# A change to a kernel

A Trainium2 kernel in Tile for eight cores. Each change is traced through the code before it is run; then its result is given, and at the end why.

## The inputs

From the reference program:

~~~python
kernel_name = 'mk_xattn_ffn_d1_seqx_r4_a0ad05'
~~~

The reference program's inputs, by name, type and shape, before any split over the cores:

~~~text
x: bfloat16 [4, 1024, 256]
ctx_1024: bfloat16 [4, 77, 256]
L0_xattn_Wq: bfloat16 [256, 256]
L0_xattn_Wkv: bfloat16 [256, 512]
L0_xattn_Wout: bfloat16 [256, 256]
L0_xattn_bout: bfloat16 [256]
L0_ffn_w_fc: bfloat16 [1024, 256]
L0_ffn_b_fc: bfloat16 [1024]
L0_ffn_w_proj: bfloat16 [256, 1024]
L0_ffn_b_proj: bfloat16 [256]
~~~

## The kernel

This version passes the check below. Parts that the changes do not touch are left out, as marked.

~~~python
import concourse.bass as bass
from concourse import mybir
F32 = mybir.dt.float32
BF = mybir.dt.bfloat16
F16 = mybir.dt.float16
I32 = mybir.dt.int32
ALU = mybir.AluOpType
ACTF = mybir.ActivationFunctionType
AX = mybir.AxisListType
N_CTX = 77
EPS = 1e-5
TINY = 2.0 ** -126
LOGIT_BOUND = 60.0
EARLY = 2
BIAS1 = {'v1': 88, 'v3': -11, 'flag': 50, 'stat3': 26, 'post2': 49, 'v00': 117, 'stat2': 32, 'vc': 37, '': 37, 'x0': 31, 'v0': 62, 'fc1': 96, 'unit': 26, 'fc0': -8, 'sq': 42, 'sums': -22, 'v2': 140, 'head1': 31, 'head3': 13, 'post1': 15, 'weights': 47, 'head2': 42, 'gelu': -6, 'post0': 44}
BIAS2 = {'sums': 40, 'ffn0': 36, 'last': 57, 'ffn2': 24, 'unit': 34, 'ffn1': 28}
NEG = -1e30
def input_shard_spec():
    batch = ("core_a", "core_b")
    every = ("core_a", "core_b", "hbm")
    return {
        "x": (batch, None, None),
        "ctx_1024": (batch, None, None),
        "L0_ffn_w_fc": (every, None),
        "L0_ffn_w_proj": (None, every),
    }
class Op:
    def __init__(self, eng, dur, fn, deps, key, alloc, free):
        self.eng, self.dur, self.fn, self.deps, self.key = eng, dur, fn, list(deps), key
        self.alloc, self.free, self.start, self.after = alloc, free, None, None
class Graph:
    SLOTS = {"m": 3, "s": 2, "o": 1, "p": 4, "pp": 2}
    LOOKAHEAD = 0.12
    def __init__(self):
        self.ops, self.tag = [], ""
    def add(self, eng, dur, fn, deps=(), key=0.0, alloc=None, free=None):
        op = Op(eng, dur, fn, [d for d in deps if d is not None], key, alloc, free)
        op.tag = self.tag
        self.ops.append(op)
        return op
    def chain(self, parts, deps, key, alloc=None):
        a = None
        for dur, fn in parts:
            a = self.add("PE", dur, fn, [*deps, a] if a is None else [a], key, alloc)
            alloc = None
        return a
    def emit_plain(self):
        for op in self.ops:
            op.fn()
    def rank(self, hints, bias):
        after = {id(op): [] for op in self.ops}
        for op in self.ops:
            for d in [*op.deps, op.after]:
                if d is not None and id(d) in after:
                    after[id(d)].append(op)
        for a, b in hints:
            after[id(a)].append(b)
        tail = {}
        def walk(op):
            if id(op) not in tail:
                tail[id(op)] = op.dur + max((walk(n) + (0.2 if n.eng != op.eng else 0.0) for n in after[id(op)]), default=0.0)
            return tail[id(op)]
        for op in self.ops:
            op.key = -walk(op) - bias.get(op.tag, 0.0)
    def emit(self, busy=None, held=None, filler=None):
# ... lines 66 to 70 left out
        todo = list(self.ops)
        own = {"ACT": 0.1, "DVE": 0.13, "POOL": 0.1}
        order = []
        while todo:
# ... lines 75 to 102 left out
        order.sort(key=lambda op: op.start)
# ... lines 104 to 115 left out
def kernel(tc, ins, outs):
# ... lines 117 to 120 left out
    GROUPS = [list(range(8))]
    vec, act, pool, pe, sync = nc.vector, nc.scalar, nc.gpsimd, nc.tensor, nc.sync
    consts = tc.tile_pool(name="consts", bufs=1)
    work = tc.tile_pool(name="work", bufs=3)
    pbuf = tc.tile_pool(name="pbuf", bufs=4)
    psS = tc.tile_pool(name="psS", bufs=2, space=bass.MemoryType.PSUM)
    psO = tc.tile_pool(name="psO", bufs=1, space=bass.MemoryType.PSUM)
    psM = tc.tile_pool(name="psM", bufs=3, space=bass.MemoryType.PSUM)
    with consts as cp, work as wp, pbuf as pp, psS as sp, psO as op_, psM as mp:
        def ctile(shape, dt, name):
            return cp.tile(shape, dt, name=name)
        def stile():
            return sp.tile([128, 2, 512], F32, name="s")
# ... lines 134 to 168 left out
        wk0 = ctile([128, 2, 16, 32], BF, "wk0")
# ... lines 170 to 175 left out
        kT = ctile([128, 4, 9 * 128], BF, "kT")
        xT = ctile([128, 2, 8 * 128], F16, "xT")
        cT = ctile([128, 2, 128], BF, "cT")
# ... lines 179 to 182 left out
        NPART = 2
        ppart = [ctile([128, 16, 128], BF, f"ppart{i}") for i in range(NPART)]
        zind = ctile([128, 92], BF, "zind")
        pm = ctile([128, 65], BF, "pm")
# ... lines 187 to 201 left out
        flag = ctile([1, 1], I32, "flag")
        pscr = [ctile([128, 8, 128], BF, f"pscr{i}") for i in range(2)]
        xTv = xT[:].rearrange("p k (t m two) -> p k t m two", t=8, two=2)
        def rstd_act(dst, var, bias):
            act.activation(dst, var, ACTF.Ln, bias=bias)
            act.activation(dst, dst, ACTF.Exp, scale=-0.5)
        def stats(t0, t1):
            st = wp.tile([128, 8, 6], F32, name="st1")
            for t in range(t0, t1):
                vec.bn_stats(st[:, t, :], xk[:, t, :])
            for t in range(t0, t1):
                vec.bn_aggr(mv1[:, t, :], st[:, t, :])
        def trans_x(ps, t):
            for k in range(2):
                for i in range(2):
                    pe.matmul(ps[:, k, 128 * i:128 * i + 128], xk[:, t + i, 128 * k:128 * k + 128], diag[:, t + i, :],
                              start=k == 0 and i == 0, stop=k == 1 and i == 1, skip_group_check=True)
        def x_evac(ps, t, k0, k1):
            vec.tensor_scalar(xT[:, k0:k1, 128 * t:128 * t + 256], ps[:, k0:k1], 60000.0, -60000.0, ALU.min, ALU.max)
        def center(ps, src):
            for k in range(2):
                for kk in range(2):
                    pe.matmul(ps[:, k, :], (Cd if k == kk else Co)[:], src(kk), start=kk == 0, stop=kk == 1)
        def mk_diag(t0, t1):
            for t in range(t0, t1):
                vec.tensor_scalar_mul(diag[:, t, :], ident[:], scl[:, t:t + 1])
        def k_evac(eng, ps, g, t):
            eng(kT[:, g:g + 2, 128 * (t + 1):128 * (t + 3)], ps)
        def q_mm(ps, c, g):
            for k in range(2):
                pe.matmul(ps, wqp[:, k, 4 * g:4 * g + 4, :], xTv[:, k, 2 * c:2 * c + 2, :, bass.ds(par_pe, 1)],
                          start=k == 0, stop=k == 1)
        def k_mm(ps, g, t):
            for k in range(2):
                pe.matmul(ps, wkp[:, k, 4 * g:4 * g + 4, :], xT[:, k, 128 * t:128 * t + 256], start=k == 0, stop=k == 1)
        def v_mm(ps, s):
            for k in range(2):
                if s == 0:
                    pe.matmul(ps, cT[:, k, :], wk_d[:, k, 256:512], start=k == 0, stop=k == 1)
                else:
                    pe.matmul(ps, xT[:, k, 128 * (s - 1):128 * s], wvc[:, k, :], start=k == 0, stop=k == 1)
        def v_evac(ps, s0, s1):
            act.copy(vaug[:, s0:s1, :, 0:16], ps.rearrange("p s (h d) -> p s h d", h=16))
        def scatter_q(c, engs):
            qv = qz[c][:].rearrange("p (g hh) q -> p g hh q", hh=4)
            for hh in range(4):
                if engs[hh]:
                    engs[hh](qv[32 * hh:32 * hh + 32, :, hh, :], qT[32 * hh:32 * hh + 32, c, :, :])
        def units(c):
            slots = {0: ["p", 1, 0], 3: ["p", 7, 0, 1, 2, 3, 4, 5, 6]}.get(c) or list(range(2 * c + 2)) + ["p"]
            if c == 0:
                slots = [1, "p", 0]
            r = []
            for s in slots:
                if s == "p":
                    r.append((c, "part", 0, 2 * c + 2))
                else:
                    r += [(c, "full", gp, s) for gp in range(2)]
            return r
        def do_s(u, ps):
            c, kind, gp, s = u
            for b in range(2):
                if kind == "full":
                    g = 2 * gp + b
                    pe.matmul(ps[:, b, :], kT[:, g, 128 * s:128 * s + 128], qz[c][:, 4 * g:4 * g + 4, :], start=True, stop=True)
                else:
                    for i in range(2):
                        g = 2 * b + i
                        pe.matmul(ps[:, b, 256 * i:256 * i + 256], kT[:, g, 128 * s:128 * s + 128],
                                  qz[c][:, 4 * g:4 * g + 4, 64:128], start=i == 0, stop=i == 1, skip_group_check=True)
        npart = [0]
        def do_exp(u, ps, pt=None):
            c, kind, gp, s = u
            if kind == "part":
                pt = ppart[npart[0] % NPART]
                npart[0] += 1
                act.activation(pt[:, :, 64:128], ps[:].rearrange("p b (h q) -> p (b h) q", h=8), ACTF.Exp, scale=0.25)
            else:
                if pt is None:
                    pt = pp.tile([128, 8, 128], BF, name="p")
                act.activation(pt[:].rearrange("p h q -> p (h q)"), ps[:].rearrange("p b n -> p (b n)"), ACTF.Exp, scale=0.25)
            return pt
        def do_mask(u, pt):
            c, kind, gp, s = u
            if kind == "part":
                vec.tensor_mul(pt[:, :, 64:128], pt[:, :, 64:128], mask[:])
            elif s == 2 * c + 1:
                vec.tensor_mul(pt[:, :, 0:64], pt[:, :, 0:64], mask[:, 0:8, :])
        def do_pv(u, pt, O, first):
            c, kind, gp, s = u
            rows = N_CTX if s == 0 else 128
            nh, h0 = (16, 0) if kind == "part" else (8, 8 * gp)
            for i in range(nh):
                pe.matmul(O[:, h0 + i, :], pt[0:rows, i, :], vaug[0:rows, s, h0 + i, :], start=first and i == 0,
                          stop=kind == "part", skip_group_check=True)
        def quant_max(src, nblk, tag):
            am = wp.tile([128, nblk], F32, name=f"{tag}_am")
            m = wp.tile([128, nblk], BF, name=f"{tag}_m")
            vec.tensor_reduce(am[:], src.rearrange("p (b i) -> p b i", i=32), AX.X, ALU.max, apply_absolute_value=True)
            vec.tensor_single_scalar(am[:].bitcast(I32), am[:].bitcast(I32), 0x7F800000, ALU.bitwise_and)
            vec.tensor_scalar(m[:], am[:], TINY, 24.0, ALU.max, ALU.mult)
            return m[:].unsqueeze(2).broadcast_to([128, nblk, 32])
        def blk(ap):
            return ap.rearrange("p (b i) -> p b i", i=32)
        def quant_free(src, dst, nblk, tag):
            m = quant_max(src, nblk, tag)
            vec.tensor_tensor(blk(dst), blk(src), m, ALU.add)
            vec.tensor_tensor(blk(dst), blk(dst), m, ALU.subtract)
        def mtile(shape, dt):
            return mp.tile(shape, dt, name="m")
        T = {}
        def put(name, tile):
            T[name] = tile
            return tile
        def b_head(G, tp, key, kl, rst, qz_ready, sc_eng):
            t, c = 2 * tp, tp
            n = f"h{tp}"
            vc, pc = vec.tensor_copy, pool.tensor_copy
            bank = "o" if tp == 1 else "m"
            dg = G.add("DVE", 0.33, lambda: mk_diag(t, t + 2), [rst], key) if tp > 1 else None
            o = G.add("PE", 0.27, lambda: trans_x(put(n + "x", (op_ if tp == 1 else mp).tile([128, 2, 256], F32, name=bank)), t),
                      [dg], key=key, alloc=bank)
            ex = G.add("DVE", 0.6, lambda: x_evac(T[n + "x"], t, 0, 2), [o], key, free=bank)
            def qmm(g):
                if g == 0:
                    put(n + "q", mtile([128, 4, 128], F32))
                for i in range(g, g + 2):
                    q_mm(T[n + "q"][:, i, :], c, i)
            qm = G.chain([(0.28, lambda g=g: qmm(g)) for g in (0, 2)], [ex], kl, "m")
            qe = G.add("DVE", 0.6, lambda: vc(qT[:, c], T[n + "q"][:]), [qm], kl, free="m")
            if sc_eng == "DVE":
                sc = [G.add("DVE", 0.8, lambda: scatter_q(c, [vc] * 4), [qe, qz_ready], kl)]
            else:
                sc = [G.add("DVE", 0.4, lambda: scatter_q(c, [vc, vc, None, None]), [qe, qz_ready], kl),
                      G.add("POOL", 1.1, lambda: scatter_q(c, [None, None, pc, pc]), [qe, qz_ready], kl)]
            ke = []
            for gp in range(2):
                def kmm(b, gp=gp):
                    if b == 0:
                        put(f"{n}k{gp}", mtile([128, 2, 256], F32))
                    k_mm(T[f"{n}k{gp}"][:, b, :], 2 * gp + b, t)
                km = G.chain([(0.27, lambda b=b, kmm=kmm: kmm(b)) for b in range(2)], [ex], kl, "m")
                ke.append(G.add("DVE", 0.6, lambda gp=gp: k_evac(vc, T[f"{n}k{gp}"][:], 2 * gp, t), [km], kl, free="m"))
            return ex, ke, sc, qe
        def b_v(G, t, key, deps):
            n = f"v{t}"
            def mm(i):
                if i == 0:
                    put(n, mtile([128, 2, 256], F32))
                v_mm(T[n][:, i, :], t + 1 + i)
            o = G.chain([(0.27, lambda i=i: mm(i)) for i in range(2)], deps, key, "m")
            return G.add("ACT", 0.48, lambda: v_evac(T[n][:], t + 1, t + 3), [o], key, free="m")
        def b_post(G, c, key, deps, okey, split=None):
            n = f"p{c}"
            halves = split or [(0, 16, deps)]
            def o1(h0, h1):
                if h0 == 0:
                    put(n + "rs", wp.tile([128, 16], F32, name="rs"))
                    put(n + "at", wp.tile([128, 16, 16], BF, name="at"))
                vec.reciprocal(T[n + "rs"][:, h0:h1], Os[c][:, h0:h1, 16])
            def o2(h0, h1):
                vec.tensor_mul(T[n + "at"][:, h0:h1], Os[c][:, h0:h1, 0:16],
                               T[n + "rs"][:, h0:h1].unsqueeze(2).broadcast_to([128, h1 - h0, 16]))
            def o3():
                tp = put(n + "t", mtile([128, 2, 128], BF))
                atf = T[n + "at"][:].rearrange("p h d -> p (h d)")
                for k in range(2):
                    pe.transpose(tp[:, k, :], atf[:, 128 * k:128 * k + 128], ident[:])
            def o4():
                vec.tensor_copy(put(n + "aT", wp.tile([128, 2, 128], BF, name="aT"))[:], T[n + "t"][:])
            def o5():
                yp = put(n + "y", mtile([128, 256], F32))
                for k in range(2):
                    pe.matmul(yp[:], T[n + "aT"][:, k, :], wo[:, k, :], start=k == 0, stop=k == 1)
            def o6():
                vec.tensor_add(put(n + "x", wp.tile([128, 256], F32, name="x1"))[:], T[n + "y"][:], xb[:, c, :])
            def o7():
                pool.tensor_add(x1b[:, c, :], T[n + "x"][:], bp_b[:])
            def o8():
                vec.bn_stats(put(n + "st", wp.tile([128, 6], F32, name="st2"))[:], T[n + "x"][:])
            def o9():
                vec.bn_aggr(put(n + "mv", wp.tile([128, 2], F32, name="mv2"))[:], T[n + "st"][:])
            def o10():
                y2 = put(n + "r", wp.tile([128, 1], F32, name="y2"))
                pool.tensor_scalar_add(y2[:], T[n + "mv"][:, 1:2], EPS)
                pool.tensor_tensor(y2[:], y2[:], half_t[:], ALU.pow)
            def o11():
                xn2 = put(n + "xn", wp.tile([128, 256], F32, name="xn2"))
                vec.tensor_scalar(xn2[:], T[n + "x"][:], T[n + "mv"][:, 0:1], T[n + "r"][:], ALU.subtract, ALU.mult)
            def o13():
                put(n + "q", wp.tile([128, 256], BF, name="t2"))
            def o14():
                tp = put(n + "u", mtile([128, 2, 128], BF))
                for k in range(2):
                    pe.transpose(tp[:, k, :], T[n + "q"][:, 128 * k:128 * k + 128], ident[:])
            def o15():
                vec.tensor_copy(xqT[:, :, 128 * c:128 * c + 128], T[n + "u"][:])
            done = []
            for h0, h1, d in halves:
                a = G.add("DVE", 0.1, lambda h0=h0, h1=h1: o1(h0, h1), d, okey)
                done.append(G.add("DVE", 0.07 + (h1 - h0) / 60, lambda h0=h0, h1=h1: o2(h0, h1), [a], okey, free="o" if h1 == 16 else None))
            B[f"free_o{c}"] = done[-1]
            a = G.add("PE", 0.14, o3, done, key, alloc="m")
            a = G.add("DVE", 0.2, o4, [a], key, free="m")
            a = G.add("PE", 0.27, o5, [a], key, alloc="m")
            a = G.add("DVE", 0.34, o6, [a, B.get(f"xb{c}")], key, free="m")
            B[f"x1b{c}"] = G.add("POOL", 0.63, o7, [a], key + 2)
            a = G.add("DVE", 0.34, o8, [a], key)
            a = G.add("DVE", 0.08, o9, [a], key)
            a = G.add("POOL", 0.7, o10, [a], key)
            a = G.add("DVE", 0.33, o11, [a], key)
            mo, a = b_quant(G, n + "z", lambda: T[n + "xn"][:], lambda: T[n + "q"][:], 8, key, [a], "DVE",
                            (lambda: pm[:, 0:64].rearrange("p (two b) -> p two b", two=2)[:, :, 0:8], lambda: pm[:, 0:8]) if split else
                            (lambda: cached([128, 8], BF, n + "zm")[:], lambda: cache[n + "zm"][:]), pre=o13, sub=not split)
            a = G.add("PE", 0.14, o14, [a], key, alloc="m")
            a = G.add("DVE", 0.2, o15, [a], key, free="m")
            return [a, b_turn(G, n + "mT", pm, pmT, 65, key, [mo], "ACT")] if split else [a]
        cache = {}
        def cached(shape, dt, name):
            if name not in cache:
                cache[name] = ctile(shape, dt, name)
            return cache[name]
        def b_quant(G, n, src, dst, nblk, key, deps, add_eng, m, pre=None, sub=False):
            w = nblk * 32
            fill, use = m
            def mb():
                return use().unsqueeze(2).broadcast_to([128, nblk, 32])
            def q1():
                if pre:
                    pre()
                vec.tensor_reduce(cached([128, nblk], F32, n + "am")[:], blk(src()), AX.X, ALU.max, apply_absolute_value=True)
            def q2():
                am = cache[n + "am"][:].bitcast(I32)
                vec.tensor_single_scalar(am, am, 0x7F800000, ALU.bitwise_and)
            def q3():
                o = fill()
                am = cache[n + "am"][:]
                if len(o.shape) == 3:
                    am = am.unsqueeze(1).broadcast_to(list(o.shape))
                vec.tensor_scalar(o, am, TINY, 24.0, ALU.max, ALU.mult)
            def q4():
                (vec if add_eng == "DVE" else pool).tensor_tensor(blk(dst()), blk(src()), mb(), ALU.add)
            a = G.add("DVE", 0.07 + w / 960, q1, deps, key)
            a = G.add("DVE", 0.08, q2, [a], key)
            b = a = G.add("DVE", 0.08, q3, [a], key)
            a = G.add(add_eng, 0.07 + w / 960 if add_eng == "DVE" else 0.05 + w / 485, q4, [a], key)
            if sub:
                a = G.add("DVE", 0.07 + w / 960, lambda: vec.tensor_tensor(blk(dst()), blk(dst()), mb(), ALU.subtract), [a], key)
            return b, a
        def b_turn(G, n, src, dst, rows, key, deps, eng="DVE"):
            def tr():
                pe.transpose(put(n, mtile([rows, 128], BF))[:], src[:], ident[:])
            o = G.add("PE", 0.1, tr, deps, key, alloc="m")
            return G.add(eng, 0.2, lambda: (vec.tensor_copy if eng == "DVE" else act.copy)(dst[:], T[n][:]), [o], key, free="m")
        def b_fc(G, c, key, deps):
            r = []
            for hf in range(2):
                def mm(i, hf=hf):
                    if i == 1:
                        put(f"f{c}{hf}", mtile([128, 512], F32))
                    fc_mm(T[f"f{c}{hf}"][:], c, hf, i, i == 1)
                def ev(hf=hf):
                    hs = slice(512 * hf, 512 * hf + 512)
                    vec.tensor_tensor(hb[:, c, hs], T[f"f{c}{hf}"][:], bfc_b[:, hs], ALU.add)
                o = G.chain([(0.27, lambda i=i, mm=mm: mm(i)) for i in (1, 2)], deps, key, "m")
                r.append(G.add("DVE", 0.6, ev, [o], key, free="m"))
            return r
        def b_weights(G, key):
            srcs = (lambda: wfc_d[:], lambda: wpj_d[:].rearrange("p a k -> p (a k)"))
            qs = []
            for i in range(2):
                qs.append(b_quant(G, f"w{i}", srcs[i], lambda i=i: T[f"wq{i}"][:], 8, key, (), "POOL",
                                  (lambda i=i: cached([128, 8], BF, f"wm{i}")[:], lambda i=i: cache[f"wm{i}"][:]),
                                  pre=lambda i=i: put(f"wq{i}", wp.tile([128, 256], BF, name=f"wq{i}")), sub=True)[1])
            def tr():
                ps = put("wt", mtile([128, 4, 128], BF))
                for k in range(2):
                    pe.transpose(ps[:, k, :], T["wq0"][:, 128 * k:128 * k + 128], ident[:])
                    pe.transpose(ps[:, 2 + k, :], T["wq1"][:, 128 * k:128 * k + 128], ident[:])
            def ev():
                vec.tensor_copy(put("wm", ctile([128, 512], BF, "wmine"))[:], T["wt"][:].rearrange("p a n -> p (a n)"))
            def comm():
                with tc.collective(replica_groups=GROUPS, shared_outs=[wT[:]], sems=1) as cc:
                    cc.remote_dma_broadcast_einops(wT[:], T["wm"][:], remote_sem=cc.sems[0], repeat="R p f -> S p R f")
                    cc.wait_inc(cc.sems[0], 16, acquire=[wT[:]])
# ... lines 487 to 490 left out
        def neg_hi(dst, ps):
            vec.tensor_scalar_mul(dst[0:64], ps, -1.0)
        def neg_lo(dst, ps):
            vec.scalar_tensor_tensor(dst[32:64], ps[32:64], -1.0, dst[32:64], ALU.mult, ALU.subtract)
        def b_sums_fc(G, key):
            for hf in range(2):
                def mm(k, hf=hf):
                    if k == 0:
                        put(f"bs{hf}", mtile([64, 512], F32))
                    pe.matmul(T[f"bs{hf}"][:], zind[:, 28 - 4 * k:92 - 4 * k], wT[:, 4 * hf:4 * hf + 4, 128 * k:128 * k + 128],
                              start=k == 0, stop=k == 1)
                sl = slice(512 * hf, 512 * hf + 512)
                a = G.chain([(0.27, lambda k=k, mm=mm: mm(k)) for k in range(2)], (), key, "m")
                a = G.add("DVE", 0.6, lambda hf=hf, sl=sl: neg_hi(Bfc[:, sl], T[f"bs{hf}"][:]), [a], key)
                B[f"Bfc{hf}"] = G.add("DVE", 0.6, lambda hf=hf, sl=sl: neg_lo(Bfc[:, sl], T[f"bs{hf}"][:]), [a], key, free="m")
        def b_sums_pj(G, key, deps):
            def mp_(r0):
                if r0 == 0:
                    put("bsp", mtile([64, 256], F32))
                for r in (r0, r0 + 1):
                    pe.matmul(T["bsp"][:], zind[:, 28 - 4 * r:92 - 4 * r], wT[:, r, 256:512], start=r == 0, stop=r == 7)
            a = G.chain([(0.27, lambda r=r: mp_(r)) for r in range(0, 8, 2)], deps, key, "m")
            a = G.add("DVE", 0.34, lambda: neg_hi(Bpj[:], T["bsp"][:]), [a], key)
            B["Bpj"] = G.add("DVE", 0.34, lambda: neg_lo(Bpj[:], T["bsp"][:]), [a], key, free="m")
        def fc_mm(ps, c, hf, i, first=False):
            if i == 0:
                pe.matmul(ps, pmT[:], Bfc[:, 512 * hf:512 * hf + 512], start=True, stop=False)
            else:
                pe.matmul(ps, xqT[:, i - 1, 128 * c:128 * c + 128], wT[:, 4 * hf:4 * hf + 4, 128 * (i - 1):128 * i],
                          start=first, stop=i == 2)
        def trans_h(ps, c, j0, j1):
            for j in range(j0, j1):
                pe.transpose(ps[:, j - j0, :], hq[:, c, 128 * j:128 * j + 128], ident[:])
        def proj_mm(ps, c, j0, j1):
            for j in range(j0, j1):
                pe.matmul(ps[:], hqT[:, c, j, :], wT[:, j, 256:512], start=False, stop=j == 7)
        def gather(c):
            with tc.collective(replica_groups=GROUPS, shared_outs=[eo[c][:]], sems=1) as cc:
                cc.remote_dma_broadcast_einops(eo[c][:], ob[:, c, :], remote_sem=cc.sems[0], repeat="R p f -> S p R f")
                cc.wait_inc(cc.sems[0], 16, acquire=[eo[c][:]])
            sync.dma_start(out=out[:, 256 * c:256 * c + 256, :].rearrange("b (p two) d -> p b two d", two=2),
                           in_=eo[c][:].rearrange("p (b two) d -> p b two d", two=2))
        def b_ffn2(G, c, key, deps, tail=False):
            tr, mos = [], []
            for hf in range(2):
# ... lines 536 to 541 left out
                o = G.add("PE", 0.27, lambda hf=hf: trans_h(put(f"t{c}{hf}", mtile([128, 4, 128], BF)), c, 4 * hf, 4 * hf + 4),
                          [q], key, alloc="m")
                def ev(j0, j1, fn, hf=hf):
                    return lambda: fn(hqT[:, c, 4 * hf + j0:4 * hf + j1], T[f"t{c}{hf}"][:, j0:j1])
                if not tail:
                    tr.append([G.add("ACT", 0.48, ev(0, 4, act.copy), [o], key, free="m") if c >= EARLY else
                               G.add("DVE", 0.34, ev(0, 4, vec.tensor_copy), [o], key, free="m")])
                else:
                    tr.append([G.add("ACT", 0.3, ev(0, 2, act.copy), [o], key),
                               G.add("DVE", 0.2, ev(2, 4, vec.tensor_copy), [o], key, free="m")])
            mo = b_turn(G, f"gmT{c}", gm[c], gmT[c], 64, key, mos, "ACT" if c >= EARLY else "DVE")
            def corr():
                pe.matmul(put(f"o{c}", mtile([128, 256], F32))[:], gmT[c][:], Bpj[:], start=True, stop=False)
            p = G.add("PE", 0.13, corr, [mo], key, alloc="m")
            p1 = p
            for j in range(0, 8, 2):
                p1 = G.add("PE", 0.27, lambda j=j: proj_mm(T[f"o{c}"], c, j, j + 2), [*tr[j // 4], p1], key)
            o = G.add("DVE", 0.34, lambda: vec.tensor_add(ob[:, c, :], T[f"o{c}"][:], x1b[:, c, :]),
                      [p1, B.get(f"x1b{c}")], key, free="m")
            o = G.add("POOL", 0.3, lambda: gather(c), [o], key)
            o = G.add("DMA", 1.5, lambda: None, [o], key)
            o = G.add(f"LINK{c}", 1.4, lambda: None, [o], key)
            o = B[f"out{c}"] = G.add("DMA", 1.6, lambda: None, [o], key)
            return o
        sqk = ctile([128, 4, 9 * 128], BF, "sqk")
        sqq = ctile([128, 4, 4, 128], BF, "sqq")
        kq = ctile([128, 32], BF, "kq")
        def b_flag(G, key, deps):
            def mm(g):
                if g == 0:
                    put("fl", mtile([128, 13, 16], F32))
                ps = T["fl"]
                for s in range(9):
                    pe.matmul(ps[:, s, 4 * g:4 * g + 4], sqk[:, g, 128 * s:128 * s + 128], ind[:],
                              start=True, stop=True, skip_group_check=True)
                for c in range(4):
                    pe.matmul(ps[:, 9 + c, 4 * g:4 * g + 4], sqq[:, c, g, :], ind[:],
                              start=True, stop=True, skip_group_check=True)
            def red():
                ps = T["fl"]
                vec.tensor_reduce(kq[:, 16:32], ps[:, 9:13, :].rearrange("p c h -> p h c"), AX.X, ALU.max)
                vec.tensor_reduce(kq[:, 0:16], ps[:, 0:9, :].rearrange("p s h -> p h s"), AX.X, ALU.max)
            def f1():
                vec.tensor_reduce(put("m32", wp.tile([32, 1], F32, name="m32"))[:], T["flt"][:], AX.X, ALU.max)
            def f2():
                vec.transpose(put("row", wp.tile([32, 32], F32, name="row"))[:], T["m32"][:].broadcast_to([32, 32]))
            def f3():
                vec.tensor_mul(put("pr", wp.tile([1, 16], F32, name="pr"))[:], T["row"][0:1, 0:16], T["row"][0:1, 16:32])
            def f4():
                vec.tensor_reduce(put("pm", wp.tile([1, 1], F32, name="pm"))[:], T["pr"][:], AX.X, ALU.max)
            def f5():
                vec.tensor_single_scalar(flag[:], T["pm"][:], 16.0 * LOGIT_BOUND * LOGIT_BOUND, ALU.is_le)
            a = None
            for g in range(4):
                a = G.add("PE", 0.34, lambda g=g: mm(g), [a, *deps], key, alloc="m" if g == 0 else None)
            a = G.add("DVE", 0.36, red, [a], key, free="m")
            a = G.add("PE", 0.1, lambda: pe.transpose(put("flt", mtile([32, 128], BF))[:], kq[:], ident[:]), [a], key, alloc="m")
            a = G.add("DVE", 0.2, f1, [a], key, free="m")
            for f in (f2, f3, f4, f5):
                a = G.add("DVE", 0.1, f, [a], key)
            return a
        seq = [u for c in range(4) for u in units(c)]
        starts = [0, 5, 14, 27, 44]
        S, Os, P, B = {}, {}, {}, {}
        def b_unit(G, i, s_deps, pv_deps, key_off=0.0, with_pv=True):
            u = seq[i]
            c, kind, gp, s = u
            if i not in S:
                def fs():
                    S[i] = stile()
                    do_s(u, S[i])
                B[f"S{i}"] = G.add("PE", 0.53, fs, s_deps, i + key_off, alloc="s")
                B[f"S{i}"].after = B.get(f"S{i - 1}")
            ptag = "pp" if kind == "part" else "p"
            e = G.add("ACT", 0.91, lambda: P.update({i: do_exp(u, S[i])}), [B.get(f"S{i}")],
                      i + key_off, alloc=ptag, free="s")
            e.after = B.get(f"E{i - 1}")
            B[f"E{i}"] = e
            if kind == "part" or s == 2 * c + 1:
                e = G.add("DVE", 0.6 if kind == "part" else 0.34, lambda: do_mask(u, P[i]), [e, B.get("mask")], i + 0.6 + key_off)
            def pv():
                if i == starts[c]:
                    Os[c] = op_.tile([128, 16, 17], F32, name="o")
                do_pv(u, P[i], Os[c], i == starts[c])
            if not with_pv:
                return None
            B[f"V{i}"] = G.add("PE", 0.4 if kind == "part" else 0.2, pv, [e, B.get(f"V{i - 1}"), *pv_deps], i + 2.3 + key_off,
                               alloc="o" if i == starts[c] else None, free=ptag)
            return B[f"V{i}"]
        act.preload_act_table_set("natural_log_exp_and_others")
        with tc.manual_schedule():
            par_pe = pe.partition_id() % 2
            vec.memset(warm[:].bitcast(F32), 0.0)
            pool.memset(ident[:], 1.0)
            pool.affine_select(out=ident[:], in_=ident[:], pattern=[[1, 128]], compare_op=ALU.is_equal,
                               fill=0.0, base=0, channel_multiplier=-1)
            vec.memset(Co[:], -1.0 / 256)
            vec.memset(eps_t[:], EPS)
            vec.memset(half_t[:], -0.5)
            pool.tensor_scalar_add(Cd[:], ident[:], -1.0 / 256)
            pool.memset(wqp[:].rearrange("p a h d -> p (a h d)").bitcast(F32), 0.0)
            pool.memset(wkp[:].rearrange("p a h d -> p (a h d)").bitcast(F32), 0.0)
            pool.memset(cT[:, :, N_CTX:128], 0.0)
            pool.memset(wk0[:].rearrange("p a h d -> p (a h d)").bitcast(F32), 0.0)
            for k in range(2):
                pool.tensor_copy(wk0[:, k, :, 0:16], wk_d[:, k, 0:256].rearrange("p (h d) -> p h d", h=16))
            vec.memset(qz[0][:].rearrange("p h q -> p (h q)").bitcast(F32), 0.0)
            wps = op_.tile([128, 512], F32, name="o")
            def warmup(n):
                for _ in range(n):
                    pe.matmul(wps[:], warm[:, 0:128], warm[:], start=True, stop=True)
            warmup(5)
            stats(0, 2)
            rstd_act(scl[:, 0:2], mv1[:, 0:2, 1], eps_t[:])
            mk_diag(0, 2)
            psA = mtile([128, 256], F32)
            for k in range(2):
                pe.matmul(psA[:], Co[:], wq_d[:, k, :], start=k == 0, stop=k == 1)
            vec.tensor_tensor(wqp[:, :, :, 0:16], wq_d[:].rearrange("p k (h d) -> p k h d", d=16),
                              psA[:].rearrange("p (h d) -> p h d", d=16).unsqueeze(1).broadcast_to([128, 2, 16, 16]), ALU.add)
            warmup(1)
            psB = mtile([128, 2, 256], F32)
            center(psB, lambda k: wk_d[:, k, 0:256])
            jk = wp.tile([128, 256], BF, name="jk")
            sm = wp.tile([128, 2], F32, name="sm")
            sq = wp.tile([128, 2], F32, name="sq")
            def sums(t):
                act.activation(jk[:], xk[:, 2 + t, :], ACTF.Identity, scale=1.0 / 256, accum_out=sm[:, t:t + 1])
                act.activation(jk[:], xk[:, 2 + t, :], ACTF.Square, scale=1.0 / 16, accum_out=sq[:, t:t + 1])
            sums(0)
            sums(1)
            vec.tensor_mul(sm[:], sm[:], sm[:])
            vec.tensor_sub(sq[:], sq[:], sm[:])
            act.copy(wkp[:, :, :, 0:16], psB[:].rearrange("p k (h d) -> p k h d", d=16))
            xps = mtile([128, 2, 256], F32)
            trans_x(xps, 0)
# ... lines 678 to 680 left out
            for k in range(2):
                pe.transpose(psC[:, k, 0:N_CTX], ctx_sb[0:N_CTX, 128 * k:128 * k + 128], ident[0:N_CTX, 0:N_CTX])
            act.copy(cT[:, :, 0:N_CTX], psC[:, :, 0:N_CTX])
            rstd_act(scl[:, 2:4], sq[:], eps_t[:])
            mk_diag(2, 4)
            qz0 = qz[0][:].rearrange("p (g hh) q -> p g hh q", hh=4)
# ... lines 687 to 689 left out
            G = Graph()
# ... lines 691 to 695 left out
            def zero_f32(ap):
                return lambda: pool.memset(ap, 0.0)
            def qz_flat(c):
                return qz[c][:].rearrange("p h q -> p (h q)").bitcast(F32)
            B["mask"] = G.add("POOL", 0.98, lambda: pool.tensor_copy(
                mask[:], mask2[:, bass.ds(par_pool, 1), :].broadcast_to([128, 16, 64])), key=-9)
            B["pp0"] = G.add("POOL", 0.46, zero_f32(ppart[0][:, :, 0:64].bitcast(F32)), key=-7)
            B["qz1"] = G.add("POOL", 0.89, zero_f32(qz_flat(1)), key=-6)
            B["ones"] = G.add("POOL", 0.64, lambda: pool.memset(vaug[:, :, :, 16:17], 1.0), key=-5)
            B["pp1"] = G.add("POOL", 0.46, zero_f32(ppart[1][:, :, 0:64].bitcast(F32)), key=-4)
            B["qz2"] = G.add("POOL", 0.89, zero_f32(qz_flat(2)), key=3)
            B["qz3"] = G.add("POOL", 0.89, zero_f32(qz_flat(3)), key=10)
            for c in range(4):
                B[f"xb{c}"] = G.add("POOL", 0.63, lambda c=c: pool.tensor_add(xb[:, c, :], xq[:, c, :], bo_b[:]), key=2 + 6 * c)
            def misc():
                pool.memset(ind[:], 1.0)
                pool.affine_select(out=ind[:], in_=ind[:], pattern=[[-32, 4]], compare_op=ALU.is_ge,
                                   fill=0.0, base=0, channel_multiplier=1)
                pool.affine_select(out=ind[:], in_=ind[:], pattern=[[32, 4]], compare_op=ALU.is_ge,
                                   fill=0.0, base=31, channel_multiplier=-1)
                pool.memset(zind[:], 0.0)
                for z in (28, 60):
                    pool.tensor_copy(zind[:, z:z + 4], ind[:])
                pool.memset(pm[:], 0.0)
                pool.memset(pm[:, 64:65], 1.0)
            B["misc"] = G.add("POOL", 1.0, misc, key=9)
            def sc0(eng, ps, gp, hhs):
                for hh in hhs:
                    r = slice(32 * hh, 32 * hh + 32)
                    eng(qz0[r, 2 * gp:2 * gp + 2, hh, :], ps[r])
            def k0mm(gp, b):
                if b == 0:
                    put(f"k0{gp}", mtile([128, 2, 256], F32))
                k_mm(T[f"k0{gp}"][:, b, :], 2 * gp + b, 0)
            def q0mm():
                ps = put("q01", mtile([128, 2, 128], F32))
                for b in range(2):
                    q_mm(ps[:, b, :], 0, 2 + b)
            ready0 = [[], []]
            o = G.add("ACT", 1.06, lambda: sc0(act.copy, psQ, 0, range(4)), [], -20, free="m")
            ready0[0].append(o)
            o = G.chain([(0.22, lambda b=b: k0mm(0, b)) for b in range(2)], [], -20, "m")
            ready0[0].append(G.add("DVE", 0.6, lambda: k_evac(vec.tensor_copy, T["k00"][:], 0, 0), [o], -20, free="m"))
            q1 = G.add("PE", 0.22, q0mm, [], -19, alloc="m")
            o = G.add("ACT", 0.53, lambda: sc0(act.copy, T["q01"], 1, (0, 1)), [q1], -19)
            ready0[1].append(G.add("DVE", 0.67, lambda: sc0(vec.tensor_copy, T["q01"], 1, (2, 3)), [o], -18, free="m"))
            o = G.chain([(0.22, lambda b=b: k0mm(1, b)) for b in range(2)], [], -18, "m")
            ready0[1].append(G.add("DVE", 0.6, lambda: k_evac(vec.tensor_copy, T["k01"][:], 2, 0), [o], -18, free="m"))
            G.tag = "vc"
            def vcen():
                center(put("vc", mtile([128, 2, 256], F32)), lambda k: wk_d[:, k, 256:512])
            o = G.add("PE", 0.53, vcen, [], 1.8, alloc="m")
            wv = G.add("ACT", 0.48, lambda: act.copy(wvc[:], T["vc"][:]), [o], 2.2, free="m")
            G.tag = "x0"
            def xk0():
                ps = put("x0", mtile([128, 4, 128], F32))
                for g in range(4):
                    for k in range(2):
                        pe.matmul(ps[:, g, :], wk0[:, k, 4 * g:4 * g + 4, :], cT[:, k, :], start=k == 0, stop=k == 1)
            o = G.add("PE", 0.53, xk0, (), 1.1, alloc="m")
            k0o = G.add("ACT", 0.48, lambda: act.copy(kT[:, :, 0:128], T["x0"][:]), [o], 1.1, free="m")
            G.tag = "v0"
            vv = {0: b_v(G, 0, 2.8, [wv, B["ones"]])}
            G.tag = "v00"
            def v00():
                v_mm(put("v00", mtile([128, 1, 256], F32))[:, 0], 0)
            o = G.add("PE", 0.27, v00, [B["ones"]], 2, alloc="m")
            v00o = G.add("ACT", 0.36, lambda: v_evac(T["v00"][:], 0, 1), [o], 3, free="m")
            heads = {}
            keys = {1: (-4, -3, 4), 2: (4, 6, 11), 3: (15, 17, 23)}
            for tp in (1, 2, 3):
                k0, k1, kv = keys[tp]
                G.tag = f"stat{tp}"
                if tp == 1:
                    rst = None
                else:
                    st = [G.add("DVE", 0.85, lambda t=2 * tp: stats(t, t + 2), (), k0)]
                    rst = G.add("ACT", 0.42, lambda t=2 * tp: rstd_act(scl[:, t:t + 2], mv1[:, t:t + 2, 1], eps_t[:]), st, k0)
                G.tag = f"head{tp}"
                heads[tp] = b_head(G, tp, k0, k1, rst, B[f"qz{tp}"], "POOL" if tp == 1 else "DVE")
                G.tag = f"v{tp}"
                vv[tp] = b_v(G, 2 * tp, kv, [wv, heads[tp][0]])
            G.tag = "sq"
            sqs = []
            for c in range(4):
                def fsq(c=c):
                    if c == 0:
                        pool.tensor_mul(sqk[:, :, 0:128], kT[:, :, 0:128], kT[:, :, 0:128])
                    pool.tensor_mul(sqk[:, :, 128 * (2 * c + 1):128 * (2 * c + 3)], kT[:, :, 128 * (2 * c + 1):128 * (2 * c + 3)],
                                    kT[:, :, 128 * (2 * c + 1):128 * (2 * c + 3)])
                sqs.append(G.add("POOL", 2.1 + (1.1 if c == 0 else 0), fsq, heads[c][1] if c else (), 24))
                if c == 0:
                    for hh in range(4):
                        r = slice(32 * hh, 32 * hh + 32)
                        sqs.append(G.add("POOL", 1.1, lambda r=r, hh=hh: pool.tensor_mul(
                            sqq[r, 0], qz0[r, :, hh, :], qz0[r, :, hh, :])))
                else:
                    sqs.append(G.add("POOL", 1.1, lambda c=c: pool.tensor_mul(sqq[:, c], qT[:, c], qT[:, c]), [heads[c][3]]))
            G.tag = "flag"
            B["flag"] = b_flag(G, 29, [*sqs, B["misc"]])
            G.tag = "weights"
            wready = b_weights(G, 6)
            FENCE = starts[3] + 9
            for i in range(FENCE):
                c, kind, gp, s = seq[i]
                sd, pd = [], [v00o if s == 0 else vv[(s - 1) // 2]]
                sd += heads[c][2] if c else ready0[gp] + (ready0[1] if kind == "part" else [])
                if s == 0:
                    sd.append(k0o)
                if s > 2:
                    h = heads[(s - 1) // 2]
                    sd += h[1] if kind == "part" else [h[1][gp]]
                if kind == "part":
                    pd.append(B[f"pp{c % 2}"])
                G.tag = "unit"
                last = b_unit(G, i, sd, pd, with_pv=i < FENCE - 2)
                if i + 1 == starts[c + 1] and c < 3:
                    G.tag = f"post{c}"
                    B[f"x{c}"] = b_post(G, c, 0, [last], 0)
                    if c < EARLY:
                        G.tag = f"fc{c}"
# ... lines 817 to 823 left out
            for c in range(3):
                hints.append((B[f"free_o{c}"], B[f"V{starts[c + 1]}"]))
            G.tag = "sums"
            b_sums_pj(G, 0, [wready, B["misc"]])
            G.tag = "gelu"
            o = G.add("ACT", 1.3, lambda: act.preload_act_table_set("gelu_and_others"), [B[f"E{FENCE - 1}"]], 100)
            for c in range(EARLY):
                o = G.add("ACT", 0.91, lambda c=c: act.activation(hb[:, c], hb[:, c], ACTF.Gelu), [o, *B[f"fc{c}"]], 100 + c)
            G.add("ACT", 1.3, lambda: act.preload_act_table_set("natural_log_exp_and_others"), [o], 110)
            G.rank(hints, BIAS1)
            G.emit(busy={"DVE": 0.2, "ACT": 0.2, "POOL": 0.2}, held={"m": 1})
        rv = nc.values_load(flag[0:1, 0:1], min_val=0, max_val=1)
        with tc.If(rv == 0):
            with tc.manual_schedule():
                W0, W1 = S[FENCE - 2], S[FENCE - 1]
                onec = wp.tile([128, 1], F32, name="onec")
                dm2 = wp.tile([128, 2, 256], BF, name="dm2")
                dm = wp.tile([128, 256], BF, name="dm")
                mpad = wp.tile([128, 4, 128], BF, name="mpad")
                vec.tensor_reduce(onec[:], ident[:].rearrange("p (a b) -> p a b", b=32)[:, :, 16], AX.X, ALU.add)
                pool.memset(dm2[:], 0.0)
                for pr in range(2):
# ... lines 846 to 850 left out
                for c in range(4):
                    mx = wp.tile([128, 16, 2], F32, name="mx")
# ... lines 853 to 869 left out
                    mm = wp.tile([128, 16], F32, name="mm")
# ... lines 871 to 879 left out
                O = Os[3]
                for c in range(4):
                    for n, u in enumerate(units(c)[:FENCE - starts[c]]):
                        W = (W0, W1)[n % 2]
# ... lines 884 to 889 left out
                    if c < 3:
                        Os[c] = O
                        H = Graph()
# ... lines 893 to 899 left out
        with tc.manual_schedule():
            G = Graph()
# ... lines 902 to 907 left out
            for i in (FENCE - 2, FENCE - 1):
                def pv(i=i):
                    do_pv(seq[i], P[i], Os[3], False)
                B[f"V{i}"] = G.add("PE", 0.2, pv, [B.get(f"V{i - 1}")], free="p")
# ... lines 912 to 924 left out
            for hf in range(2):
                def fm(hf=hf):
                    put(f"fps{hf}", stile()[:, 0, :] if hf == 0 else op_.tile([128, 512], F32, name="o")[:])
                    fc_mm(T[f"fps{hf}"], 3, hf, 0)
# ... lines 929 to 937 left out
            def filler():
                if "fill" not in T:
                    put("fill", stile())
                pe.matmul(T["fill"][:, 0, 0:256], warm[:, 0:128], warm[:, 0:256], start=True, stop=True)
# ... lines 942 to 952 left out
~~~

## The check

Each version is built for the chip and then run in the instruction-level simulator with its race detector on. The run must end, and the outputs must be finite and agree with the reference within bounds. A version can fail by a data race, a semaphore race, a deadlock, NaN or inf, wrong values, a read of memory that it has not written, or a refusal by the build. The simulator fills memory that was never written with NaN and refuses most reads of bytes that still belong to an earlier tile. Tile gives a tile its slot at its first write; tiles of one tag take their slots in the order in which the code first writes them, while other ready work may be reordered; a deadlock over slots is found when the kernel is built.

## Change 1, to the kernel above

~~~diff
--- before.py
+++ after.py
@@ -12,8 +12,8 @@
 TINY = 2.0 ** -126
 LOGIT_BOUND = 60.0
 EARLY = 2
-BIAS1 = {'v1': 88, 'v3': -11, 'flag': 50, 'stat3': 26, 'post2': 49, 'v00': 117, 'stat2': 32, 'vc': 37, '': 37, 'x0': 31, 'v0': 62, 'fc1': 96, 'unit': 26, 'fc0': -8, 'sq': 42, 'sums': -22, 'v2': 140, 'head1': 31, 'head3': 13, 'post1': 15, 'weights': 47, 'head2': 42, 'gelu': -6, 'post0': 44}
-BIAS2 = {'sums': 40, 'ffn0': 36, 'last': 57, 'ffn2': 24, 'unit': 34, 'ffn1': 28}
+BIAS1 = {'x0': -4, 'unit3': 24, 'sums': -1, 'head1k': 10, 'head3q': 4, 'fc0': 15, 'post0': 8, 'weights': -1, 'v1': 15, 'unit0': -8, 'post1': 4, 'head3': 2, 'stat3': -4, 'head2q': 15}
+BIAS2 = {'ffn1': 11, 'unit3': 56, 'unit': 355, 'ffn0': 572, 'last': 141, 'ffn2': 43, 'pv3': 39, 'sums': 6}
 NEG = -1e30
 def input_shard_spec():
     batch = ("core_a", "core_b")
@@ -327,6 +327,7 @@
                     put(n + "q", mtile([128, 4, 128], F32))
                 for i in range(g, g + 2):
                     q_mm(T[n + "q"][:, i, :], c, i)
+            G.tag = f"head{tp}q"
             qm = G.chain([(0.28, lambda g=g: qmm(g)) for g in (0, 2)], [ex], kl, "m")
             qe = G.add("DVE", 0.6, lambda: vc(qT[:, c], T[n + "q"][:]), [qm], kl, free="m")
             if sc_eng == "DVE":
@@ -335,13 +336,15 @@
                 sc = [G.add("DVE", 0.4, lambda: scatter_q(c, [vc, vc, None, None]), [qe, qz_ready], kl),
                       G.add("POOL", 1.1, lambda: scatter_q(c, [None, None, pc, pc]), [qe, qz_ready], kl)]
             ke = []
+            G.tag = f"head{tp}k"
             for gp in range(2):
                 def kmm(b, gp=gp):
                     if b == 0:
                         put(f"{n}k{gp}", mtile([128, 2, 256], F32))
                     k_mm(T[f"{n}k{gp}"][:, b, :], 2 * gp + b, t)
                 km = G.chain([(0.27, lambda b=b, kmm=kmm: kmm(b)) for b in range(2)], [ex], kl, "m")
-                ke.append(G.add("DVE", 0.6, lambda gp=gp: k_evac(vc, T[f"{n}k{gp}"][:], 2 * gp, t), [km], kl, free="m"))
+                ke.append(G.add("ACT" if tp == 1 else "DVE", 0.48 if tp == 1 else 0.6, lambda gp=gp: k_evac(
+                    act.copy if tp == 1 else vc, T[f"{n}k{gp}"][:], 2 * gp, t), [km], kl, free="m"))
             return ex, ke, sc, qe
         def b_v(G, t, key, deps):
             n = f"v{t}"
@@ -386,10 +389,29 @@
                 pool.tensor_scalar_add(y2[:], T[n + "mv"][:, 1:2], EPS)
                 pool.tensor_tensor(y2[:], y2[:], half_t[:], ALU.pow)
             def o11():
-                xn2 = put(n + "xn", wp.tile([128, 256], F32, name="xn2"))
-                vec.tensor_scalar(xn2[:], T[n + "x"][:], T[n + "mv"][:, 0:1], T[n + "r"][:], ALU.subtract, ALU.mult)
-            def o13():
-                put(n + "q", wp.tile([128, 256], BF, name="t2"))
+                xc = put(n + "xc", wp.tile([128, 256], F32, name="xc"))
+                vec.tensor_scalar_sub(xc[:], T[n + "x"][:], T[n + "mv"][:, 0:1])
+            def o12():
+                vec.tensor_reduce(cached([128, 8], F32, n + "xa")[:], blk(T[n + "xc"][:]), AX.X, ALU.max, apply_absolute_value=True)
+            def z1():
+                vec.tensor_scalar_mul(cached([128, 8], F32, n + "za")[:], cache[n + "xa"][:], T[n + "r"][:])
+            def z2():
+                am = cache[n + "za"][:].bitcast(I32)
+                vec.tensor_single_scalar(am, am, 0x7F800000, ALU.bitwise_and)
+            def z3():
+                if split:
+                    o = pm[:, 0:64].rearrange("p (two b) -> p two b", two=2)[:, :, 0:8]
+                    vec.tensor_scalar(o, cache[n + "za"][:].unsqueeze(1).broadcast_to([128, 2, 8]), TINY, 24.0, ALU.max, ALU.mult)
+                else:
+                    vec.tensor_scalar(cached([128, 8], BF, n + "zm")[:], cache[n + "za"][:], TINY, 24.0, ALU.max, ALU.mult)
+            def zm():
+                return (pm[:, 0:8] if split else cache[n + "zm"][:]).unsqueeze(2).broadcast_to([128, 8, 32])
+            def z4():
+                q = put(n + "q", wp.tile([128, 256], BF, name="t2"))
+                vec.scalar_tensor_tensor(blk(q[:]), blk(T[n + "xc"][:]), T[n + "r"][:], zm(), ALU.mult, ALU.add)
+            def z5():
+                q = T[n + "q"][:]
+                vec.tensor_tensor(blk(q), blk(q), zm(), ALU.subtract)
             def o14():
                 tp = put(n + "u", mtile([128, 2, 128], BF))
                 for k in range(2):
@@ -408,11 +430,16 @@
             B[f"x1b{c}"] = G.add("POOL", 0.63, o7, [a], key + 2)
             a = G.add("DVE", 0.34, o8, [a], key)
             a = G.add("DVE", 0.08, o9, [a], key)
-            a = G.add("POOL", 0.7, o10, [a], key)
-            a = G.add("DVE", 0.33, o11, [a], key)
-            mo, a = b_quant(G, n + "z", lambda: T[n + "xn"][:], lambda: T[n + "q"][:], 8, key, [a], "DVE",
-                            (lambda: pm[:, 0:64].rearrange("p (two b) -> p two b", two=2)[:, :, 0:8], lambda: pm[:, 0:8]) if split else
-                            (lambda: cached([128, 8], BF, n + "zm")[:], lambda: cache[n + "zm"][:]), pre=o13, sub=not split)
+            st = a
+            r = G.add("POOL", 0.7, o10, [st], key)
+            a = G.add("DVE", 0.33, o11, [st], key)
+            a = G.add("DVE", 0.34, o12, [a], key)
+            a = G.add("DVE", 0.08, z1, [a, r], key)
+            a = G.add("DVE", 0.08, z2, [a], key)
+            mo = a = G.add("DVE", 0.08, z3, [a], key)
+            a = G.add("DVE", 0.34, z4, [a], key)
+            if not split:
+                a = G.add("DVE", 0.34, z5, [a], key)
             a = G.add("PE", 0.14, o14, [a], key, alloc="m")
             a = G.add("DVE", 0.2, o15, [a], key, free="m")
             return [a, b_turn(G, n + "mT", pm, pmT, 65, key, [mo], "ACT")] if split else [a]
@@ -606,6 +633,7 @@
         def b_unit(G, i, s_deps, pv_deps, key_off=0.0, with_pv=True):
             u = seq[i]
             c, kind, gp, s = u
+            G.tag = f"unit{c}"
             if i not in S:
                 def fs():
                     S[i] = stile()
@@ -625,6 +653,7 @@
                 do_pv(u, P[i], Os[c], i == starts[c])
             if not with_pv:
                 return None
+            G.tag = f"pv{c}"
             B[f"V{i}"] = G.add("PE", 0.4 if kind == "part" else 0.2, pv, [e, B.get(f"V{i - 1}"), *pv_deps], i + 2.3 + key_off,
                                alloc="o" if i == starts[c] else None, free=ptag)
             return B[f"V{i}"]
@@ -642,6 +671,7 @@
             pool.memset(wqp[:].rearrange("p a h d -> p (a h d)").bitcast(F32), 0.0)
             pool.memset(wkp[:].rearrange("p a h d -> p (a h d)").bitcast(F32), 0.0)
             pool.memset(cT[:, :, N_CTX:128], 0.0)
+            pool.memset(kT[:, :, N_CTX:128], 0.0)
             pool.memset(wk0[:].rearrange("p a h d -> p (a h d)").bitcast(F32), 0.0)
             for k in range(2):
                 pool.tensor_copy(wk0[:, k, :, 0:16], wk_d[:, k, 0:256].rearrange("p (h d) -> p h d", h=16))
@@ -751,9 +781,9 @@
                 ps = put("x0", mtile([128, 4, 128], F32))
                 for g in range(4):
                     for k in range(2):
-                        pe.matmul(ps[:, g, :], wk0[:, k, 4 * g:4 * g + 4, :], cT[:, k, :], start=k == 0, stop=k == 1)
-            o = G.add("PE", 0.53, xk0, (), 1.1, alloc="m")
-            k0o = G.add("ACT", 0.48, lambda: act.copy(kT[:, :, 0:128], T["x0"][:]), [o], 1.1, free="m")
+                        pe.matmul(ps[:, g, 0:N_CTX], wk0[:, k, 4 * g:4 * g + 4, :], cT[:, k, 0:N_CTX], start=k == 0, stop=k == 1)
+            o = G.add("PE", 0.33, xk0, (), 1.1, alloc="m")
+            k0o = G.add("ACT", 0.31, lambda: act.copy(kT[:, :, 0:N_CTX], T["x0"][:, :, 0:N_CTX]), [o], 1.1, free="m")
             G.tag = "v0"
             vv = {0: b_v(G, 0, 2.8, [wv, B["ones"]])}
             G.tag = "v00"
~~~

### Trace

1. The diff, hunk by hunk.
 - BIAS1/BIAS2: new priority numbers and new tag names. They change emission order only.
 - b_head: two tag assignments; for tp == 1 the kT evacuation moves from DVE to ACT (PSUM tag "m", kT columns 384:640).
 - b_post: xn2 is replaced by xc [128,256] F32 in wp; new cached xa and za [128,8] F32; zm, pm, t2 and the statistic r are used in a new order.
 - b_post graph: o10 (POOL) runs beside o11/o12 (DVE) and joins at z1.
 - b_unit: tags only.
 - Preamble: `pool.memset(kT[:, :, N_CTX:128], 0.0)`.
 - xk0/k0o: 77 columns instead of 128 in PSUM tile "x0" and kT.

2. kT context block. Every group reads `kT[:, g, 128 * s:128 * s + 128]` at s = 0, so columns 0..127 must be written. The memset writes 77..127 for g = 0..3, and `act.copy(kT[:, :, 0:N_CTX], T["x0"][:, :, 0:N_CTX])` writes 0..76. Together that is all 128, with no overlap. Previously the pad was wk0 times the zeroed part of cT, also 0, so scores are unchanged; do_pv additionally takes only `rows = N_CTX`. The memset starts at byte 154 of each row, a multiple of 2, as the Trainium skill asks of a bf16 operand in SBUF. GpSimd touches SBUF only here.

3. x0 PSUM. The tile [128,4,128] F32 is 2048 bytes, one bank. Group g writes floats 128g..128g+76: g = 0 gives 0..76, g = 3 gives 384..460. Does the start of g = 1 damage g = 0? By the Trainium skill's PSUM page it clears written-bits over the bank, not data; g = 0 had already finished its k = 1 matmul, and PE writes land in order. Columns 77..127 of each group stay unwritten, and the evacuation reads 0:N_CTX only. The stationary operand is still 128 columns, so all 128 partitions are written. The moving `cT[:, k, 0:N_CTX]` was filled by `act.copy(cT[:, :, 0:N_CTX], psC...)` before the graph. v_mm at s = 0 still reads cT 0:128, and the cT pad memset remains.

4. head1 on ACT. `eng(kT[:, g:g + 2, 128 * (t + 1):128 * (t + 3)], ps)` with t = 2, g = 0 then 2: output [128,2,256] bf16 in SBUF, input [128,2,256] F32 in one bank. ScalarE may read PSUM and write SBUF. The op keeps its dep on km and `free="m"`; heads[1][1] still holds these two ops, so units and sq depend on them. The lambda binds gp and takes tp from this call. No later rebinding of tp occurs inside b_head, so the choice act.copy/vc stays right.

5. b_post ordering. o9 writes mv; st = o9. o10 reads mv[:,1:2] and writes r on POOL. o11 reads mv[:,0:1], writes xc; o12 reads xc, writes xa. z1 has deps [o12, r]. Could z1's `T[n + "r"]` be looked up before put? The edge makes o10's emission precede z1. z4 also reads r and follows z1 through z2 and z3. The data waits are Tile's, since these accesses are ordinary tile accesses.

6. b_post names. `cached(..., n + "xa")` is created in o12 and read in z1; "za" is created in z1, masked in z2, read in z3; "zm" is created in z3 and read in z4/z5. For split, z3 writes pm columns 0:8 and 32:40, and zm() reads pm[:, 0:8], the same places as the removed fill/use pair. `mo` is z3, and b_turn on pm depends on it. pm's remaining columns come from misc. T[n+"q"] is put in z4, the first writer of t2, and read in z5 and o14; o13 and the "xn" name have no printed reader left.

7. b_post values. Old: max over a block of |(x-mean)*r|. New: max|x-mean| times r, with r > 0. A rounded fp32 multiplication by a positive constant is monotone, so the maximum commutes with it and the exponent mask receives the same bits. z4 forms (xc*r)+m and writes bf16, the former sum in one instruction. xc is held in fp32, so nothing is lost. z5 subtracts only when not split, matching `sub=not split`; the split path leaves the offset for `pmT`/`Bfc` to correct, as before. With out, in0, scalar, in1 the scalar r is [128,1] fp32, and both tensor inputs sit in SBUF from partition 0, so the quadrant hang condition does not arise.

8. Space. xc replaces xn2 at the same size and bufs; one extra 32-byte cached tile appears per c. Growth is negligible. The xc tag rotates over three slots in c order, its last reader being z4 of the same post, so a fourth write waits only on an earlier finished chain. No cycle is visible there.

9. Priorities and missing edges. Ops order by deps, so a new bias can hurt where an edge is absent. One such place: fsq for c = 0 has deps `()` yet reads kT 0:384. Could POOL now emit it before k0o or the k00/k01 evacuations? Its tail is 3.2 plus the flag chain, about 6.4, with bias 0 now. The "" ops also have bias 0: mask, pp0, qz1, ones, pp1, qz2 have tails running through the E chain, tens of microseconds, and xb0..2 through the posts. These sum to about 8 us of POOL time, most of it ahead of fsq (with qz3 included). Formerly sq held 42 against 37, so sq is now later relative to them.
 The other side: k0o has x0 bias -4 against unit0 -8, and units E3 onward cannot proceed without it. ACT work before it is roughly sc0 1.06 + 0.53, three E ops 2.7, wvc 0.48 and head1k 0.96, near 6 us. k00 and k01 come first. The margin is about 2 us by estimate, not an edge. emit is partly left out, so it is not proved.

10. Correction to step 9: the new memset covers only the pad, so an early fsq would still read unwritten columns 0:77; the estimate remains what protects it. sqq for c = 0 also has no deps, but qz0 is memset in the preamble, so an early read there would be finite.

11. Second graph and slots. Tags unit3, pv3, ffn0, last shift order there; printed deps such as `[*tr[j // 4], p1]` still bind. The "o" slot is shared by head1's x, Os and fps1: head1 needs no c = 0 result and c = 0 needs no head1 result, so either order ends. b_ffn2 and parts of emit are left out; nothing printed shows a cycle.

12. Weighing. No certain fault was found. Arithmetic is equivalent, every new name has a writer ahead of its reader, and the operands are legal. The riskiest new access is the s = 0 read of kT's pad, closed by `pool.memset(kT[:, :, N_CTX:128], 0.0)`. What remains is a possible reordering through the edge-free sq op, judged unlikely on the estimate. The forecast is that the version passes.

Verdict before the run: it passes the check (chance of passing: 85 in 100).

### Result

The version read memory that it had not written, or went out of bounds.

~~~text
concourse.bass_interp.WorkerFailure: Worker process crashed during simulation: 1 (exit code 1), 2 (exit code 1), 3 (exit code 1), 4 (exit code 1), 5 (exit code 1), 6 (exit code 1), 7 (exit code 1), 8 (exit code 1)
Worker 1 raised RuntimeError: Attempt to read data for sbuf tensor kT_156 (id: 34) accessed memory that's partially uninitialized
(The other workers' errors are in this exception's `raised`, and on stderr.)
~~~

## Trying a fix

Steps 9 and 10 name this access: `fsq` at c = 0 has no edge to `k0o`, so the new biases likely place its read of `kT` before columns 0:77 are written. Edges to `k0o` and `ready0` are needed; the `sqq` products of `qz0` lack theirs too.

~~~diff
--- before.py
+++ after.py
@@ -814,10 +814,10 @@
                     pool.tensor_mul(sqk[:, :, 128 * (2 * c + 1):128 * (2 * c + 3)], kT[:, :, 128 * (2 * c + 1):128 * (2 * c + 3)],
                                     kT[:, :, 128 * (2 * c + 1):128 * (2 * c + 3)])
-                sqs.append(G.add("POOL", 2.1 + (1.1 if c == 0 else 0), fsq, heads[c][1] if c else (), 24))
+                sqs.append(G.add("POOL", 2.1 + (1.1 if c == 0 else 0), fsq, heads[c][1] if c else [k0o, *ready0[0], *ready0[1]], 24))
                 if c == 0:
                     for hh in range(4):
                         r = slice(32 * hh, 32 * hh + 32)
                         sqs.append(G.add("POOL", 1.1, lambda r=r, hh=hh: pool.tensor_mul(
-                            sqq[r, 0], qz0[r, :, hh, :], qz0[r, :, hh, :])))
+                            sqq[r, 0], qz0[r, :, hh, :], qz0[r, :, hh, :]), [*ready0[0], *ready0[1]]))
                 else:
                     sqs.append(G.add("POOL", 1.1, lambda c=c: pool.tensor_mul(sqq[:, c], qT[:, c], qT[:, c]), [heads[c][3]]))
~~~

The first `fsq` now follows the writers of `kT` columns 0:77 and 128:384, and the memset covers 77:128. The four `sqq` products follow all scatters into `qz0`. The writers do not depend on either, so no cycle of edges arises, and no tile is added. The edges also move the emission order again; a slot deadlock or a second missing edge in left-out lines is the remaining risk, and it looks small. Chance of passing: 88 in 100.

The patched version passed the check.

The run bears out that missing edges were the fault: with them the check passes, and the message names `kT`, whose unguarded reader is `fsq` at c = 0. The `sqq` hunk is not proven, nor was the patched version run on a chip. The patch cures the fault but adds more order than needed: `fsq` also waits for the scatters, `sqq` for the `kT` evacuations. All of change 1 is kept.

## Why change 1 failed

A read emitted before its writer has no writer to wait for: Tile orders the accesses that the code has emitted, in the order of emission. For ops without an edge that order comes from `G.rank`, whose keys rest on the estimated durations along the edges and on the bias tables, and from the placement in `emit`. Before change 1 only those estimates and numbers kept the square behind its writers.

On a chip (not run) the square would take whatever SBUF held, so the maximum behind `flag` could select the wrong arm. The code settles that this harms more than the checker.

The trace in hindsight. Step 9 found the exact place and then closed it with "The margin is about 2 us by estimate, not an edge". The estimate took POOL to be busy with bias-0 ops first, with `emit` partly unseen. An estimate cannot order two ops; the missing edge together with a rewritten BIAS1 was the finding.

Its POOL sum was also wrong: the six listed memsets and copies plus three `xb` adds come to 0.98 + 0.46 + 0.89 + 0.64 + 0.46 + 0.89 + 1.89 = 6.21, and 7.10 with `qz3`, not about 8. Against the ACT work it listed, 5.73, its own list leaves a margin of 0.48 to 1.37 us, not about 2.

Step 10 rightly saw that the memset leaves 0:77 unwritten. It let the early `sqq` read go because it "would be finite", though zeros there could still falsify the maximum behind `flag`. Step 12 then ranked the pad as the riskiest access and the real fault as unlikely.

The patched version also supplies the edges to the k00 and k01 evacuations and to the printed scatters into `qz0`.

To carry over. When a change rewrites the priorities of a list scheduler, check each op's chain of dependencies against every buffer its function reads. A read with no path of edges to a writer in the same graph is protected only by the old numbers, and a timing estimate does not close it.
